# A change to a kernel

A Trainium2 kernel in raw Bass. Each change is traced through the code before it is run; then its result is given, and at the end why.

## The inputs

From the reference program:

~~~python
kernel_name = 'mk_conv_attn_hybrid_d2_conv_nhwc768_r4_7e7bc7'
~~~

The reference program's inputs, by name, type and shape:

~~~text
x: float32 [8, 32, 32, 192]
L0_conv_qkv_w: float32 [192, 576]
L0_conv_qkv_b: float32 [576]
L0_conv_proj_w: float32 [192, 192]
L0_conv_proj_b: float32 [192]
L0_conv_rel_pos_h: float32 [63, 16]
L0_conv_rel_pos_w: float32 [63, 16]
L1_attn_Wq: float32 [192, 192]
L1_attn_bq: float32 [192]
L1_attn_Wk: float32 [192, 192]
L1_attn_bk: float32 [192]
L1_attn_Wv: float32 [192, 192]
L1_attn_bv: float32 [192]
L1_ffn_W1: float32 [16, 192, 192]
L1_ffn_b1: float32 [16, 192]
L1_ffn_W2: float32 [16, 192, 192]
L1_ffn_b2: float32 [16, 192]
L1_ffn_Wg: float32 [16, 192]
L1_ffn_bg: float32 [16]
~~~

## The kernel

This version passes the check below. Parts that the changes do not touch are left out, as marked.

~~~python
from contextlib import ExitStack
import concourse.bass as bass
import numpy as np
from concourse import mybir
F32 = mybir.dt.float32
F16 = mybir.dt.float16
I32 = mybir.dt.int32
ALU = mybir.AluOpType
ACT = mybir.ActivationFunctionType
AX = mybir.AxisListType
P = 128
B, HI, WI, C = 8, 32, 32, 192
L = HI * WI
T = B * L
NH, HD = 12, 16
GH = 4
NG = NH // GH
STEPS = B * NG
CC = C // 2
KT = L // P
QH = L // 512
VW = 2 * HD
REL = HI + WI
PAIR = 2 * L
ROUNDS = T // PAIR
NCH = 3
GROUPS = 32
MAXSCALE = 64.0
E_N = 16
def make_identity(nc, pool, ident, done):
    nc.gpsimd.memset(ident[:, :], 0.0).then_inc(done, 1)
# ... lines 32 to 38 stand in the diff
    KR = RH + (8 if rel else 0)
    NA = 2 if rel else 1
    MR = 64
    BLK = QH * KT
    UNITS = GH * KT
    HALVES = 2 * UNITS
    PER_BLK = HALVES // BLK
    MAXBLK = BLK - 3
    EARLY = PER_BLK * (BLK - MAXBLK)
    ITERS = STEPS // 2
    with ExitStack() as ctx:
        def sb(n, shape, dt):
            return ctx.enter_context(nc.sbuf_tensor(f"{name}_{n}", shape, dt))
        def sem(n):
            return ctx.enter_context(nc.semaphore(f"{name}_{n}"))
# ... lines 54 to 83 stand in the diff
        exped = sem("exped")
        pvdone = sem("pvdone")
        ring_full = sem("ring_full")
        ring_free = sem("ring_free")
        maxed = sem("maxed")
# ... lines 89 to 91 left out
        stored = [sem(f"stored{i}") for i in range(QH)]
        TERMS = ((0, 0), (0, 1), (1, 0)) if rel else ((0, 0), (0, 1), (1, 0), (1, 1))
        NLOAD = ((NA + 1) * 3 + NA * 3 + 2) if rel else 2 * 4 + 2
        NLOADM = 2 * (2 + 2 + 3) if rel else 2 * 2 * 4
        NROW = NA
        CONSTS = 16 * 2 * (11 if rel else 1)
        NREL = 6
        SCORES, PVS, HALFS = 2 * BLK, BLK, QH
        def jobs_of(u, first, last):
            after = [[] for _ in range(BLK + 1)]
            for blk in range(BLK):
# ... lines 103 to 105 left out
            if not (last and u == 1):
                after[MAXBLK].insert(2, ("rows",))
            after[KT + 2].append(("back", 0, 0))
            if not (first and u == 0):
                after[2].append(("back", -1, 1))
            if last and u == 1:
                after[BLK].append(("back", 0, 1))
            return after
        FIRST = [("max", j, 0) for j in range(HALVES)] + [("rows",)] + [("max", j, 1) for j in range(EARLY)]
        PROLOGUE = len(FIRST)
        def number(first, last):
            at, out = 0, []
# ... lines 118 to 126 left out
        JOBS_LAST, _ = number(False, True)
# ... lines 128 to 154 left out
        def _(pool):
            def load_terms(s, buf, n):
                at = slice(HD * n, HD * n + HD)
                for c in range(NA):
                    pool.dma_start(A[buf][c][at, :, :], qk(s, TERMS[n][0], 0)).then_inc(loaded[buf], 16)
                pool.dma_start(K[buf][at, :, :], qk(s, TERMS[n][1], 1)).then_inc(loaded[buf], 16)
            def load_rel(s, buf, c, half):
                w, h = QR + WI * half, RH + 4 * half
                pool.dma_start(A[buf][c][w:w + WI, :, :], rel_w(s, half)).then_inc(loaded[buf], 16)
                if half == 0:
                    pool.dma_start(A[buf][c][RH:RH + 8, :, :], RLH[s, c].rearrange("i (k h) t -> (i k) h t", h=GH))\
                        .then_inc(loaded[buf], 16)
            def load_values(s, buf, part):
                x = slice(KT // 2 * part, KT // 2 * part + KT // 2)
                pool.dma_start(V[buf][:, x, :, :], VN[s][:, x, :, :]).then_inc(loaded[buf], 16)
            def load_max_terms(s, buf, r, n):
                of = slice(64 * r + HD * n, 64 * r + HD * n + HD)
                pool.dma_start(AM[buf][0][of, :, :], qk_pair(s, TERMS[n][0], 0, r)).then_inc(loadedm[buf], 16)
                pool.dma_start(KM[buf][of, :, :], qk_pair(s, TERMS[n][1], 1, r)).then_inc(loadedm[buf], 16)
            def load_max_rel(s, buf, r, half):
                am, at = AM[buf][half], 64 * r
                if half == 1:
                    pool.dma_start(am[at:at + HD, :, :], qk_pair(s, 0, 0, r)).then_inc(loadedm[buf], 16)
                pool.dma_start(am[at + HD:at + HD + WI, :, :],
                               RL[s, 0].rearrange("(k r p) t -> r k p t", p=2, r=2)[r]).then_inc(loadedm[buf], 16)
                pool.dma_start(am[at + HD + WI:at + 64, :, :],
                               RLH[s].rearrange("x i (k r p) t -> i r x k (p t)", p=2, r=2)[0, r, 4 * half:4 * half + 4])\
                    .then_inc(loadedm[buf], 16)
            def load_maxima(s, buf, blk):
                if rel:
                    if blk == 0:
                        load_max_terms(s, buf, 0, 0)
                        load_max_terms(s, buf, 1, 0)
                    elif blk < 5:
                        load_max_rel(s, buf, blk % 2, (blk - 1) // 2)
                elif blk < 8:
                    load_max_terms(s, buf, blk % 2, blk // 2)
            def load(s, buf, blk):
                if rel:
                    if blk in (5, 6, 7):
                        load_terms(s, buf, blk - 5)
                    elif blk in (8, 9, 10, 11):
                        load_rel(s, buf, blk % 2, (blk - 8) // 2)
                elif blk in (8, 9, 10, 11):
                    load_terms(s, buf, blk - 8)
# ... lines 200 to 211 stand in the diff
                    pool.wait_ge(pvdone, s * PVS + blk + 2)
                    nc.gpsimd.sem_inc(paced, 1)
                    if not last:
                        load_maxima(s + 2, u, blk)
                    load(s + 1, 1 - u, blk)
# ... lines 217 to 221 left out
        def _(sp):
            def row_of_maxima(buf, free):
                sp.wait_ge(ring_free, free)
                for c in range(NA):
                    sp.dma_start(A[buf][c][R:R + 1, :, :].rearrange("o h (t q) -> o (h t) q", q=P), MT[:, :])\
                      .then_inc(mrow, 16)
            def rel_rows(s, buf, blk):
                c, kt, qh = blk % 2, blk % KT, blk // KT
                sp.wait_ge(scores, s * SCORES + 2 * (blk - 2) + 2)
                cols = slice(512 * qh, 512 * qh + 512)
                sp.dma_start(A[buf][c][RH:RH + 8, :, cols],
                             RLH[s, kt].rearrange("i (k h) t -> (i k) h t", h=GH)[:, :, cols]).then_inc(relrow[c], 16)
            def store(s, qh, base, n):
                sp.wait_ge(ring_free, base + n + 4)
                sp.dma_start(OD[s][:, 4 * qh:4 * qh + 4, :],
                             OS[:, qh, :, :].rearrange("p (t h) d -> p t (h d)", t=4)).then_inc(stored[qh], 16)
            for qh in range(QH):
                nc.sync.sem_inc(stored[qh], 16)
# ... lines 240 to 264 stand in the diff
                more = not (last and u == 1)
                if early is not None and u == 0 and not first:
                    early.tokens(sp, (i - 1) * early.per, ROUNDS * PAIR // P - (ITERS - 2) * early.per if last else early.per)
                for blk in range(BLK):
                    if rel and blk % KT < KT - 2:
                        rel_rows(s, u, blk + 2)
                    if early is not None and first and blk % 5 == 3:
                        sp.wait_ge(pvdone, s * PVS + blk + 2)
                        early.weights(sp, u, blk // 5)
                    if early is not None and last and u == 0 and blk == 6:
                        for qh in range(QH):
                            sp.wait_ge(stored[qh], 16 + 16 * 2 * NG)
                    if early is not None and last and u == 0 and blk in range(6, 12):
                        sp.wait_ge(pvdone, s * PVS + blk + 2)
                        early.attn(sp, OD, blk - 6)
                    if blk == 4 and not (first and u == 0):
                        store(s - 1, 1, base, back_number(jobs, u, -1, 1))
                    if blk == KT + 4:
# ... lines 283 to 294 left out
            for qh in range(QH):
                sp.wait_ge(stored[qh], 16 * STEPS + 16)
        @block.tensor
        def _(pe):
            def job(jn, j, base, slot, free, buf, halves, rows):
                pe.wait_ge(ring_free, base + free)
                if j[0] == "max":
                    r, half, p, qt, _ = max_of(j[1])
                    b = (buf + j[2]) % 2
                    at = slice(64 * r, 64 * r + MR)
                    mm = nc.tensor.matmul(psR[:, slot, :], AM[b][half][at, p, P * qt:P * qt + P],
                                          KM[b][at, p, 512 * half:512 * half + 512], start=True, stop=True)
                elif j[0] == "rows":
                    pe.wait_ge(maxed, rows + 1)
# ... lines 309 to 332 left out
            def step(i, u, jobs, base, first, last, slot, free):
# ... lines 334 to 337 left out
                for blk in range(BLK):
                    kt, qh = blk % KT, blk // KT
                    if blk == MAXBLK and not last:
                        pe.wait_ge(loadedm[u], i * (16 * NLOADM) + 32 * NLOADM)
# ... lines 342 to 344 left out
                    def some(part):
                        for jn, j in part:
                            job(jn, j, base, slot(jn), free(jn), u, halves, s + 1)
                    def last_pv():
                        if blk >= 1:
                            pv(u, blk - 1, blks, halves)
                        elif not (first and u == 0):
                            pv(1 - u, BLK - 1, blks - BLK, halves - QH)
# ... lines 353 to 357 left out
                if last and u == 1:
                    pv(u, BLK - 1, blks, halves)
                    for jn, j in jobs[u][BLK]:
                        job(jn, j, base, slot(jn), free(jn), u, halves, s + 1)
            pe.wait_ge(const_done, 2)
            if rel:
                pe.wait_ge(const_km[0], 16 * 6)
            pe.wait_ge(loadedm[0], 16 * NLOADM)
            for n, j in enumerate(FIRST):
                if n == HALVES + 1:
                    pe.wait_ge(loadedm[1], 16 * NLOADM)
                    if rel:
                        pe.wait_ge(const_km[1], 16 * 6)
# ... lines 371 to 373 left out
                step(0, u, JOBS_FIRST, BASE0, True, False, lambda n: first_slot(BASE0 + n), lambda n: n + 1)
            with pe.Fori(1, ITERS - 1) as i:
                for u in range(2):
                    step(i, u, JOBS, base_of(i), False, False, slot_of, slot_free)
            for u in range(2):
# ... lines 379 to 384 stand in the diff
                act.wait_ge(pvdone, s * PVS + KT * (qh + 1) + 2)
                if before is not None:
                    act.wait_ge(ring_free, before + 4)
                nc.scalar.copy(OT[:, qh, :], psO[:, :]).then_inc(otc, 1)
            def step(i, u, first, last, before):
                s = 2 * i + u
                for n in range(2 * BLK):
                    blk, pair = n // 2, n % 2
# ... lines 393 to 395 left out
                    nc.scalar.activation(PT[:, blk % 2, 2 * pair:2 * pair + 2, :], psS[:, b0:b0 + 2, :], ACT.Exp,
                                         scale=scale).then_inc(exped, 1)
                    if n == 1 and not (first and u == 0):
                        copy_out(s - 1, 1, before(u - 1, 1))
                    if n == 2 * KT + 1:
# ... lines 401 to 427 left out
        def _(dve):
            nc.vector.sem_inc(pvdone, 2)
            nc.vector.sem_inc(ring_free, 3)
            def job(jn, j, base, slot, buf, steps):
                dve.wait_ge(ring_full, base + jn + 1)
                if j[0] == "max":
                    r, half, p, qt, unit = max_of(j[1])
                    mx = MX[(buf + j[2]) % 2]
                    nc.vector.tensor_reduce(mx[:, unit, half:half + 1], psR[:, slot, :], AX.X, ALU.max)\
                        .then_inc(ring_free, 1)
                    if j[1] == HALVES - 1:
                        dve.wait_ge(ring_free, base + jn + 4)
                        nc.vector.tensor_tensor(MC[:, :], mx[:, :, 0], mx[:, :, 1], ALU.max).then_inc(maxed, 1)
                elif j[0] == "rows":
                    if steps is not None:
                        dve.wait_ge(mrow, steps * (16 * NROW) + 16 * NROW)
                    nc.vector.tensor_scalar(MT[:, :], psR[0:UNITS, slot, 0:P], -1.0 / MAXSCALE, None, ALU.mult)\
                        .then_inc(ring_free, 1)
                else:
                    qh, half = j[2], steps * QH + j[1] * QH + j[2]
                    o = psR[:, slot, :].rearrange("p (x v) -> p x v", v=VW)
                    dve.wait_ge(ring_free, base + jn + 3)
                    nc.vector.reciprocal(RC[:, :, :], o[:, :, HD:HD + 1]).then_inc(recips, 1)
                    dve.wait_ge(recips, half + 1)
                    dve.wait_ge(stored[qh], steps * 16 + (16 * j[1] + 16))
                    nc.vector.tensor_tensor(OS[:, qh, :, :], o[:, :, 0:HD], RC[:, :, :].to_broadcast([P, 4 * GH, HD]),
                                            ALU.mult).then_inc(ring_free, 1)
            for n, j in enumerate(FIRST):
# ... lines 456 to 459 left out
                        job(jn, j, base, slot(jn), u, 2 * i + u)
            for u in range(2):
                step(0, u, JOBS_FIRST, BASE0, lambda n: first_slot(BASE0 + n))
            with dve.Fori(1, ITERS - 1) as i:
                for u in range(2):
# ... lines 465 to 471 stand in the diff
    EPS = 1e-5
    with ExitStack() as ctx:
        def sb(n, shape, dt=F32):
            return ctx.enter_context(nc.sbuf_tensor(f"{name}_{n}", shape, dt))
        def ps(n, shape):
# ... lines 477 to 490 stand in the diff
        psR = ps("psR", [P, 4, 512])
        PROJ = [psV[:, 0, :], psV[:, 1, :], psR[:, 0, :], psR[:, 1, :]]
        wload = sem("wload")
        preset = sem("preset")
        xload = sem("xload")
        xnorm = sem("xnorm")
        qps = sem("qps")
        qf = sem("qf")
        vps = sem("vps")
# ... lines 500 to 511 stand in the diff
            D = sb("between", [CC, 4])
            D2 = sb("spread", [CC, 4])
            GM = sb("gmean", [CC, 4])
# ... lines 515 to 522 stand in the diff
            q2 = sem("q2")
            XS = range(0, HI, RX)
            BANKS = ([(g, hw, x0, 64 * g) for hw in range(2) for x0 in XS for g in range(2)] +
                     [(2, hw, x0, 64 * hw) for x0 in XS for hw in range(2)])
            dchain = sem("dchain")
            DC = 7
            gps = sem("gps")
# ... lines 530 to 542 stand in the diff
            MV = sb("meanvar", [P, NT, 2])
            VE = sb("variance", [P, NT])
            HALF = sb("half", [P, NT])
            RS = sb("rstd", [P, NT])
            ident = sb("ident", [P, P])
            made = sem("made")
            oload = sem("oload")
            xb = sem("xb")
            otp = sem("otp")
            ots = sem("ots")
            pps = sem("pps")
            x2 = sem("x2")
# ... lines 555 to 561 stand in the diff
        def rel_views(g, half, hw, x0, bank):
            src = psR[:, bank, :].rearrange("p (b x y) -> p b x y", b=2, x=RX)
            dst = RH[g][half][:, hw, :].rearrange("p (b h w) -> p b h w", b=2, h=HI)
            if hw == 0:
                return [dst[:, b, x0:x0 + RX, :] for b in range(2)], [src[:, b] for b in range(2)]
            return ([dst[:, b, :, x0:x0 + RX] for b in range(2)],
                    [src[:, b].rearrange("p x y -> p y x") for b in range(2)])
        block = ctx.enter_context(nc.Block())
        @block.sync
        def _(sp):
            for dst, src in ((WQK, W["wqk"].rearrange("(c p) n -> p c n", p=CC)),
                             (WV, W["wv"].rearrange("(c p) n -> p c n", p=CC)),
                             (SC, CONST["sc"])):
                sp.dma_start(dst[:], src).then_inc(wload, 16)
            with nc.allow_non_contiguous_dma(reason="biases, once"):
                sp.dma_start(BQK[:, :], W["bqk"].rearrange("(m p) -> p m", p=P)).then_inc(wload, 16)
            for t in range(2):
                sp.dma_start(BV2[:, C * t:C * t + C], W["bv"].rearrange("(o n) -> o n", o=1).to_broadcast([P, C]))\
                  .then_inc(wload, 16)
            if first:
                sp.dma_start(G[:, :], CONST["group"]).then_inc(wload, 16)
                sp.wait_ge(preset, 3)
                for r in range(2):
                    for h in range(GH):
                        for hw in range(2):
                            row = 64 * r + HD * h
                            with nc.allow_non_contiguous_dma(reason="a small table, once"):
                                sp.dma_start(RT[row:row + HD, hw, :, h], W["relT"][hw]).then_inc(wload, 16)
            else:
                sp.dma_start(WP[:], W["proj_w"].rearrange("(c p) n -> p c n", p=CC)).then_inc(wload, 16)
                sp.dma_start(BP[:, :], W["proj_b"].rearrange("(o n) -> o n", o=1).to_broadcast([P, C]))\
                  .then_inc(wload, 16)
            nc.sync.sem_inc(qkst, 16)
            nc.sync.sem_inc(vst, 16)
            nc.sync.sem_inc(rst if first else x2st, 16)
            def store_half(j, m, half):
                sp.wait_ge((hi, lo)[half], j * NCH + m + 1 + half)
                nc.sync.sem_inc(gate, 1)
                for r in range(2):
                    kind, g = (2 * m + r) // NG, (2 * m + r) % NG
                    dst = QK.rearrange("(b g) i k c t -> b g i k c t", g=NG)[bass.ds(2 * j, 2), g, half, kind]
                    sp.dma_start(dst.rearrange("b c t -> c b t"), HL[half][64 * r:64 * r + 64, m, :]
                                 .rearrange("p (b t) -> p b t", b=2)).then_inc(qkst, 16)
            with sp.Fori(0, ROUNDS) as j:
                if not first:
                    for q in range(4):
                        sp.wait_ge(x2, j * NT + 4 * (q + 1) + 4)
                        nc.sync.sem_inc(gate, 1)
                        dst = X2[bass.ds(j * PAIR + q * 512, 512), :].rearrange("(t p) c -> p t c", p=P)
                        sp.dma_start(dst, X[:, 4 * q:4 * q + 4, :]).then_inc(x2st, 16)
                for m, half in ((0, 0), (0, 1), (1, 0), (1, 1), (2, 0)):
                    store_half(j, m, half)
                    if first and m == 1:
                        sp.dma_start(Q2[64:P, half, :], HL[half][0:64, 1, :]).then_inc(q2, 16)
                sp.wait_ge(vt, j * (NT // 2) + NT // 2 + 2)
                nc.sync.sem_inc(gate, 1)
                for b in range(2):
                    for g in range(NG):
                        sp.dma_start(VN[j * (2 * NG) + (b * NG + g)],
                                     VT[:, b * KT:b * KT + KT, GH * g:GH * g + GH, :]).then_inc(vst, 16)
                if first:
                    for g in range(NG):
                        sp.wait_ge(rlo, j * NR + (2 * NR // NG, NR)[g // 2] + 4)
                        nc.sync.sem_inc(gate, 1)
                        for half in range(2):
                            for b in range(2):
                                s = j * (2 * NG) + (b * NG + g)
                                sp.dma_start(RLH[s].rearrange("x i c t -> i x c t")[half],
                                             RH[g][half][:, 0, b * L:b * L + L]).then_inc(rst, 16)
                                sp.dma_start(RL[s, half], RH[g][half][:, 1, b * L:b * L + L]).then_inc(rst, 16)
                        if g == NG // 2:
# ... lines 633 to 644 stand in the diff
            if first:
                nc.gpsimd.memset(RT[:, :, :, :], 0.0).then_inc(preset, 1)
            else:
                make_identity(nc, pool, ident, made)
            pool.wait_ge(wload, NW)
            pool.wait_ge(preset, 3 if first else 2)
            with pool.Fori(0, ROUNDS) as j:
                if first:
                    pool.wait_ge(xnorm, j * PIECES + 1)
                    nc.gpsimd.sem_inc(gate, 1)
                    src = IN[:, bass.ds(j * PAIR, PAIR)].rearrange("(c p) t -> p c t", p=CC)
                    pool.dma_start(X[:, :, :], src).then_inc(xload, 16)
                    pool.wait_ge(dchain, j * DC + DC)
                    nc.gpsimd.tensor_tensor(RS[:, :], VE[:, :], HALF[:, :], ALU.pow).then_inc(rsq, 1)
                else:
                    pool.wait_ge(x2st, j * 64 + 16)
                    pool.wait_ge(xnorm, j * PIECES + 1)
                    nc.gpsimd.sem_inc(gate, 1)
                    for b in range(2):
                        for g in range(NG):
                            pool.dma_start(O[:, KT * b:KT * b + KT, GH * HD * g:GH * HD * g + GH * HD],
                                           ON[j * (2 * NG) + (b * NG + g)])\
                                .then_inc(oload, 16)
                    pool.dma_start(X[:, :, :], IN[bass.ds(j * PAIR, PAIR), :].rearrange("(t p) c -> p t c", p=P))\
                        .then_inc(xload, 16)
                    pool.wait_ge(xload, j * 16 + 16)
                    nc.gpsimd.tensor_tensor(X[:, :, :], X[:, :, :], BP[:, :].rearrange("p (o c) -> p o c", o=1)
                                            .to_broadcast([P, NT, C]), ALU.add).then_inc(xb, 1)
                    for q in range(NT // 4):
# ... lines 674 to 679 stand in the diff
            if first:
                pe.wait_ge(split, 2)
            else:
                pe.wait_ge(made, 2)
            def group_mean(n, j, src):
                pe.wait_ge(dchain, j * DC + (2, 6)[n])
                nc.tensor.matmul(psR[0:CC, n, 0:4], G[:, :], src, start=True, stop=True).then_inc(gps, 1)
            def turn_attn(i, j):
                if i == 0:
                    pe.wait_ge(oload, j * 96 + 96)
                    pe.wait_ge(qf, j * (4 * NCH) + 2)
                    pe.wait_ge(vt, j * (NT // 2) + 2)
                pe.wait_ge(ots, j * NT + i + 1)
                for c in range(2):
                    mm = nc.tensor.transpose(psQ[0:CC, i % 2, P * c:P * c + P], O[:, i, CC * c:CC * c + CC], ident[:, :])
# ... lines 695 to 701 left out
            def turn_x(i, j):
                pe.wait_ge(xm, j * NT + i + 1)
                if i >= 2:
                    pe.wait_ge(xnorm, j * NT + i)
                for c in range(2):
                    mm = nc.tensor.transpose(psR[0:CC, 2 + i % 2, P * c:P * c + P], XM[:, i, CC * c:CC * c + CC],
                                             ident[:, :])
                mm.then_inc(xtp, 1)
            def round_of(j, last):
# ... lines 711 to 722 left out
                for m in range(NCH):
                    for q in range(PAIR // 512):
                        if first and m == 0 and q % 2 == 0:
                            pe.wait_ge(xnorm, j * PIECES + (q + 3))
                        pe.wait_ge(qf, j * (4 * NCH) + (n + 1))
# ... lines 728 to 747 left out
                if first:
                    for n in range(0, NR, 2):
                        if n == 0:
                            pe.wait_ge(hi, j * NCH + 1)
                            pe.wait_ge(lo, j * NCH + 2)
                        if n == 2 * NR // NG:
                            pe.wait_ge(q2, j * 32 + 32)
                            pe.wait_ge(hi, j * NCH + 2)
                            pe.wait_ge(lo, j * NCH + 3)
# ... lines 757 to 783 left out
        def _(act):
            nc.scalar.sem_inc(qf, 2)
            act.wait_ge(wload, NW)
            if first:
                nc.scalar.copy(RTS[0][:, :, :, :], RT[:, :, :, :]).then_inc(split, 1)
# ... lines 789 to 791 left out
            with act.Fori(0, ROUNDS) as j:
# ... lines 793 to 808 left out
                act.wait_ge(lo, j * NCH + 1)
                if first:
                    act.wait_ge(rlo, j * NR + 4)
                for m in range(NCH + 1):
                    for q in range(PAIR // 512 if m < NCH else 0):
                        act.wait_ge(qps, j * (4 * NCH) + (n + 1))
                        nc.scalar.activation(QF[:, m, 512 * q:512 * q + 512], psQ[:, n % 2, :], ACT.Identity,
                                             bias=BQK[:, m:m + 1], scale=1.0).then_inc(qf, 1)
                        n += 1
                    if m == 1:
                        act.wait_ge(qkst, j * 192 + 16)
                    if m > 0:
                        act.wait_ge(qf, j * (4 * NCH) + (4 * m + 2))
                        nc.scalar.activation(HL[0][:, m - 1, :], QF[:, m - 1, :], ACT.Identity,
                                             scale=SC[:, m - 1:m]).then_inc(hi, 1)
                if first:
                    act.wait_ge(rst, j * 384 + 16)
# ... lines 826 to 832 left out
        def _(dve):
            nc.vector.memset(VT[:, :, :, :], 1.0).then_inc(preset, 1)
# ... lines 835 to 878 left out
            def residual_and_norm(j):
                dve.wait_ge(xb, j + 1)
                for q in range(NT // 4 + 1):
                    tiles = range(4 * q, 4 * q + 4)
                    at = j * (3 * NT // 4) + 3 * q
                    if q < NT // 4:
                        for t in tiles:
                            dve.wait_ge(pps, j * NT + (t + 1))
                            nc.vector.tensor_tensor(X[:, t, :], PROJ[t % 4][:, 0:C], X[:, t, :], ALU.add).then_inc(x2, 1)
# ... lines 888 to 891 left out
                        dve.wait_ge(st, at + 1)
# ... lines 893 to 896 left out
                        dve.wait_ge(st, at + 2)
                        nc.vector.tensor_scalar(VE[:, 4 * q:4 * q + 4], MV[:, 4 * q:4 * q + 4, 1], EPS, None, ALU.add)\
                            .then_inc(st, 1)
                    if q > 0:
                        dve.wait_ge(rsq, j * (NT // 4) + q)
                        for t in range(4 * q - 4, 4 * q):
                            nc.vector.tensor_scalar(XM[:, t, :], X[:, t, :], MV[:, t, 0:1], RS[:, t:t + 1],
                                                    ALU.subtract, ALU.mult).then_inc(xm, 1)
            def low_half(j, m, tokens=slice(0, PAIR)):
                dve.wait_ge(hi, j * NCH + m + 1)
                dve.wait_ge(qkst, j * 192 + 16)
                half = nc.vector.scalar_tensor_tensor(HL[1][:, m, tokens], QF[:, m, tokens], SC[:, m:m + 1],
# ... lines 909 to 913 left out
            def round_of(j, last):
# ... lines 915 to 922 left out
                dve.wait_ge(vst, j * 96 + 16)
                for n in range(NT // 2):
# ... lines 925 to 929 left out
                    nc.vector.tensor_tensor(
                        VT[:, 2 * n:2 * n + 2, :, 0:HD].rearrange("p t h d -> p (t h) d"),
                        psV[:, n % 2, 0:2 * C].rearrange("p (x d) -> p x d", d=HD),
                        BV2[:, :].rearrange("p (x d) -> p x d", d=HD), ALU.add).then_inc(vt, 1)
                if not first:
                    low_half(j, 1)
                else:
                    for n, (g, hw, x0, _) in enumerate(BANKS):
                        if n % 4 == 3 and n // 4 < PAIR // 512:
                            at = 512 * (n // 4)
# ... lines 940 to 942 left out
                        high, _ = rel_views(g, 0, hw, x0, n % 4)
# ... lines 944 to 961 left out
CM = C + 2
EMPTY = 1 << 20
def route(nc, name, early, ON, WG, BG, X3, SLOTS, TR, IXA):
    NT = PAIR // P
    EPS = 1e-5
    with ExitStack() as ctx:
        def sb(n, shape, dt=F32):
            return ctx.enter_context(nc.sbuf_tensor(f"{name}_{n}", shape, dt))
        def ps(n, shape):
            return ctx.enter_context(nc.psum_tensor(f"{name}_{n}", shape, F32))
        def sem(n):
            return ctx.enter_context(nc.semaphore(f"{name}_{n}"))
        XR = early.X
        Os = [early.O, sb("attn", [P, 2, NG, KT, GH * HD])]
        XT = sb("xT", [CC, 2, PAIR])
# ... lines 977 to 979 left out
        HALF = sb("half", [P, NT, 1])
# ... lines 981 to 997 left out
        TRI = sb("before", [P, P])
        ONE = sb("ones", [P, P])
        ident = sb("ident", [P, P])
# ... lines 1001 to 1022 left out
        oload = [early.ol, sem("oload")]
# ... lines 1024 to 1039 left out
        NM = 4
# ... lines 1041 to 1045 left out
        def _(sp):
# ... lines 1047 to 1052 left out
            sp.dma_start(BGs[:, :], BG.rearrange("(o n) -> o n", o=1).to_broadcast([P, E_N])).then_inc(wload, 16)
# ... lines 1054 to 1064 left out
            sp.wait_ge(x3st, ROUNDS * 16)
        @block.gpsimd
        def _(pool):
# ... lines 1068 to 1078 left out
            nc.gpsimd.iota(IDF[:, :], [[P, ROUNDS * NT]], base=0, channel_multiplier=1, **exact).then_inc(made, 1)
# ... lines 1080 to 1103 left out
            pool.wait_ge(scat, ROUNDS * 16 * NT)
# ... lines 1105 to 1108 left out
        def _(pe):
# ... lines 1110 to 1114 left out
            def logits(r):
                pe.wait_ge(x3, r + 1)
                for t in range(NT):
# ... lines 1118 to 1120 left out
                    for c in range(2):
                        at = 2 * P * (t % 2) + P * c
# ... lines 1123 to 1146 left out
            pe.wait_ge(ch, ROUNDS * CH)
# ... lines 1148 to 1151 left out
            nc.tensor.transpose(psC[0:1, 0:P], TL[:, :], ident[:, :]).then_inc(fin, 1)
            pe.wait_ge(fin, 19)
            nc.tensor.transpose(psK[:, 0:NTILE], SLF[:, :], ident[0:NTILE, 0:NTILE]).then_inc(fin, 1)
        @block.scalar
        def _(act):
# ... lines 1157 to 1165 left out
        def _(dve):
            dve.wait_ge(made, NMADE)
            dve.wait_ge(early.xl, early.XDONE)
            nc.vector.tensor_copy(IDI[:, :], IDF[:, :]).then_inc(ids, 1)
            def normalise(r):
                X, at = XR[:, tiles(r), :], r * NM
# ... lines 1172 to 1180 left out
                dve.wait_ge(nm, at + 1)
# ... lines 1182 to 1184 left out
                dve.wait_ge(nm, at + 2)
                if r >= 1:
                    dve.wait_ge(rsq, r)
                nc.vector.tensor_copy(X[:, :, C:C + 1], MV[:, :, 0:1]).then_inc(nm, 1)
                nc.vector.tensor_scalar(VE[:, :, :], MV[:, :, 1:2], EPS, None, ALU.add).then_inc(nm, 1)
            def choose(r):
# ... lines 1191 to 1195 left out
                X = XR[:, tiles(r), :]
# ... lines 1197 to 1237 left out
            def step(at, ins):
                ins.then_inc(fin, 1)
                dve.wait_ge(fin, at)
# ... lines 1241 to 1262 left out
def experts(nc, name, X3, W, wl, WDONE, TLs, IXA, OUT):
# ... lines 1264 to 1267 left out
    with ExitStack() as ctx:
        def sb(n, shape, dt=F32):
            return ctx.enter_context(nc.sbuf_tensor(f"{name}_{n}", shape, dt))
        def ps(n, shape):
            return ctx.enter_context(nc.psum_tensor(f"{name}_{n}", shape, F32))
        def sem(n):
            return ctx.enter_context(nc.semaphore(f"{name}_{n}"))
# ... lines 1275 to 1277 left out
        XM = sb("xm", [P, 2, C])
# ... lines 1279 to 1282 left out
        ident = sb("ident", [P, P])
# ... lines 1284 to 1292 left out
        xm = sem("xm")
# ... lines 1294 to 1304 left out
        def _(pool):
# ... lines 1306 to 1338 left out
        def _(pe):
# ... lines 1340 to 1351 left out
            for i in range(1):
                ex = [None] * UN
                for k in range(UN + 3):
                    n = i * UN
                    if k < UN:
                        pe.wait_ge(xm, n + (k + 1))
# ... lines 1358 to 1376 left out
        def _(act):
# ... lines 1378 to 1400 left out
        def _(dve):
# ... lines 1402 to 1405 left out
            for i in range(1):
                n = i * UN
                for k in range(UN + 4):
                    if k < UN:
# ... lines 1410 to 1412 left out
                        nc.vector.tensor_scalar(XM[:, p, :], XG[:, q, 0:C], XG[:, q, C:C + 1], XG[:, q, C + 1:CM],
                                                ALU.subtract, ALU.mult).then_inc(xm, 1)
                    if k >= 4:
                        m = k - 4
                        dve.wait_ge(yp, n + (m + 1 + 2))
# ... lines 1418 to 1423 stand in the diff
    WDONE = 16 * 6
    def __init__(self, nc, ctx, X2, weights):
        self.X = ctx.enter_context(nc.sbuf_tensor("f_x", [P, T // P, CM], F32))
        self.W = [ctx.enter_context(nc.sbuf_tensor(f"f_w{i}", [CC + 1, 2, E_N, C], F32)) for i in (1, 2)]
        self.O = ctx.enter_context(nc.sbuf_tensor("f_attn", [P, 2, NG, KT, GH * HD], F32))
        self.xl = ctx.enter_context(nc.semaphore("f_xl"))
        self.ol = ctx.enter_context(nc.semaphore("f_ol"))
        self.wl = ctx.enter_context(nc.semaphore("f_wl"))
        self.X2, self.given = X2, weights
    def tokens(self, sp, t0, n):
        sp.dma_start(self.X[:, bass.ds(t0, n), 0:C],
                     self.X2[bass.ds(t0 * P, n * P), :].rearrange("(t p) c -> p t c", p=P)).then_inc(self.xl, 16)
    def attn(self, sp, OD, n):
        sp.dma_start(self.O[:, n // NG, n % NG, :, :], OD[n]).then_inc(self.ol, 16)
    def weights(self, sp, i, part):
        w, (wt, bias) = self.W[i], self.given[i]
        if part < 2:
            sp.dma_start(w[0:CC, part], wt.rearrange("(c p) e n -> c p e n", p=CC)[part]).then_inc(self.wl, 16)
        else:
            sp.dma_start(w[CC:CC + 1, 1], bias.rearrange("(o e) n -> o e n", o=1)).then_inc(self.wl, 16)
def hybrid_block(nc, a, out):
    def dram(n, shape, dt=F32):
        return nc.dram_tensor(n, shape, dt, kind=DRAM_KIND).ap()
    QK1 = dram("qk1", (STEPS, 2, 2, GH * HD, L), F16)
    RL1 = dram("rel1", (STEPS, 2, P, L), F16)
    RLH1 = dram("relh1", (STEPS, KT, 2, 4 * GH, L), F16)
    VN1 = dram("v1", (STEPS, P, KT, GH, VW))
    O1 = dram("attn1", (STEPS, P, KT, GH * HD))
    X2 = dram("x2", (T, C))
    QK2 = dram("qk2", (STEPS, 2, 2, GH * HD, L), F16)
    VN2 = dram("v2", (STEPS, P, KT, GH, VW))
    O2 = dram("attn2", (STEPS, P, KT, GH * HD))
# ... lines 1456 to 1472 stand in the diff
def constants():
    t = np.arange(L)
    onehot = np.zeros((REL + 2, L), np.float16)
    onehot[t // WI, t] = 1
    onehot[HI + t % WI, t] = 1
    onehot[REL] = MAXSCALE
    c = np.arange(CC)
    n = C // GROUPS
    group = ((c[:, None] // n == c[None, :] // n) / n).astype(np.float32)
    rows = np.arange(NCH)[None, :] * P + np.arange(P)[:, None]
    sc1 = np.where(rows < C, 1.0, HD ** -0.5).astype(np.float32)
    return {"onehot": onehot, "group": group, "sc1": sc1, "sc2": np.ones((P, NCH), np.float32)}
def kernel(**inputs):
    import concourse.bacc as _bacc
    from concourse.bass_utils import run_bass_kernel_spmd as _run
    i = {k: np.asarray(v) for k, v in inputs.items()}
    x = i["x"].reshape(T, C)
    qkv_w, qkv_b = i["L0_conv_qkv_w"], i["L0_conv_qkv_b"]
    given = {
        "x": x, "xT": x.T,
        "c_wqk": qkv_w[:, :2 * C], "c_bqk": qkv_b[:2 * C], "c_wv": qkv_w[:, 2 * C:], "c_bv": qkv_b[2 * C:],
        "relT": np.stack([i["L0_conv_rel_pos_h"][::-1].T, i["L0_conv_rel_pos_w"][::-1].T]),
        "proj_w": i["L0_conv_proj_w"], "proj_b": i["L0_conv_proj_b"],
        "a_wqk": np.concatenate([i["L1_attn_Wq"], i["L1_attn_Wk"]], 1),
        "a_bqk": np.concatenate([i["L1_attn_bq"], i["L1_attn_bk"]]),
        "a_wv": i["L1_attn_Wv"], "a_bv": i["L1_attn_bv"],
# ... lines 1499 to 1513 left out
~~~

## The check

Each version is built for the chip and then run in the instruction-level simulator with its race detector on. The run must end, and the outputs must be finite and agree with the reference within bounds. A version can fail by a data race, a semaphore race, a deadlock, NaN or inf, wrong values, a read of memory that it has not written, or a refusal by the build. The simulator fills memory that was never written with NaN and refuses most reads of bytes that still belong to an earlier tile. The race detector takes semaphore waits and drains, with what follows from them, as order. Queue order serves between TensorE's matmuls and transposes, except in the row-tile case below; on another engine it does not order a compute instruction's write after an earlier compute instruction's read, whatever the distance. It also counts as data races, when nothing orders them, two engines on one PSUM bank and 32-partition quadrant, reads included; two matmuls from different row tiles of one tiling mode into one bank and quadrant; and two Pool instructions in which different Q7 cores both read or both write the same 16 partitions, the cores being counted from each operand's start partition. A wait on an engine's compute instruction covers its earlier compute instructions. Most reads of SBUF or PSUM bytes last written under another tensor's name are refused, padding included.

## Change 1, to the kernel above

~~~diff
--- before.py
+++ after.py
@@ -32,7 +32,7 @@
     pool.wait_ge(done, 1)
     nc.gpsimd.affine_select(out=ident[:, :], in_=ident[:, :], compare_op=ALU.not_equal, fill=1.0,
                             base=0, pattern=[[-1, P]], channel_multiplier=1).then_inc(done, 1)
-def attention(nc, name, rel, scale, QK, RL, RLH, VN, OD, onehot_dram, early=None):
+def attention(nc, name, rel, scale, QK, RL, RLH, VN, OD, onehot_dram, head, early=None):
     QR = (3 if rel else 4) * HD
     R = QR + (2 * WI if rel else 0)
     RH = R + 1
@@ -54,30 +54,27 @@
         if rel:
             A = [[sb(f"qrows{i}_{c}", [KR, GH, L], F16) for c in range(NA)] for i in range(2)]
             K = [sb(f"krows{i}", [KR, GH, L], F16) for i in range(2)]
-            AM = [[sb(f"qmax{i}_{h}", [P, 2, L], F16) for h in range(2)] for i in range(2)]
-            KM = [sb(f"kmax{i}", [P, 2, L], F16) for i in range(2)]
+            AM = [head.AM, [sb(f"qmax1_{h}", [P, 2, L], F16) for h in range(2)]]
         else:
             A = [[sb(f"qrows{i}", [KR, GH, L], F16)] for i in range(2)]
             K = [sb(f"krows{i}", [KR, GH, L], F16) for i in range(2)]
-            AM = [[sb(f"qmax{i}", [P, 2, L], F16)] * 2 for i in range(2)]
-            KM = [sb(f"kmax{i}", [P, 2, L], F16) for i in range(2)]
+            AM = [head.AM, [sb("qmax1", [P, 2, L], F16)] * 2]
+        KM = [head.KM, sb("kmax1", [P, 2, L], F16)]
         V = [sb(f"v{i}", [P, KT, GH, VW], F32) for i in range(2)]
         PT = sb("probs", [P, 2, GH, 512], F32)
-        MX = [sb(f"halfmax{i}", [P, UNITS, 2], F32) for i in range(2)]
-        MC = sb("rowmax", [P, UNITS], F32)
-        MT = sb("rowmaxT", [UNITS, P], F16)
+        MX = [head.MX, sb("halfmax1", [P, UNITS, 2], F32)]
+        MC, MT, ident = head.MC, head.MT, head.ident
         OT = sb("outT", [P, QH, 512], F32)
         RC = sb("recip", [P, 4 * GH, 1], F32)
         OS = sb("out", [P, QH, 4 * GH, HD], F32)
-        ident = sb("ident", [P, P], F32)
         psS = ctx.enter_context(nc.psum_tensor(f"{name}_psS", [P, 4, 512], F32))
         psR = ctx.enter_context(nc.psum_tensor(f"{name}_psR", [P, 3, 512], F32))
         psO = ctx.enter_context(nc.psum_tensor(f"{name}_psO", [P, 512], F32))
         const_done = sem("const_done")
         const_dma = sem("const_dma")
-        const_km = [sem(f"const_km{i}") for i in range(2)]
+        const_km = [head.const_km, sem("const_km1")]
         loaded = [sem(f"loaded{i}") for i in range(2)]
-        loadedm = [sem(f"loadedm{i}") for i in range(2)]
+        loadedm = [head.loadedm, sem("loadedm1")]
         relrow = [sem(f"relrow{c}") for c in range(2)]
         mrow = sem("mrow")
         scores = sem("scores")
@@ -200,12 +197,13 @@
                 if blk in (12, 13):
                     load_values(s, buf, blk - 12)
             make_identity(nc, pool, ident, const_done)
-            for blk in range(BLK):
-                load_maxima(0, 0, blk)
-            for blk in range(BLK):
+            for blk in range(12):
                 load(0, 0, blk)
             for blk in range(BLK):
                 load_maxima(1, 1, blk)
+            head.wait_projected(pool)
+            for blk in range(12, BLK):
+                load(0, 0, blk)
             pool.wait_ge(ring_free, HALVES + 4)
             def step(s, u, last):
                 for blk in range(BLK):
@@ -240,25 +238,24 @@
             def every(rows, n):
                 k, t = rows.shape
                 return rows.rearrange("k (o t) -> k o t", o=1).to_broadcast([k, n, t])
-            for i in range(2 if rel else 0):
-                for r in range(2):
-                    at = 64 * r + HD
-                    sp.dma_start(KM[i][at:at + WI, :, :], every(onehot_dram[HI:REL, :], 2)).then_inc(const_km[i], 16)
-                    for half in range(2):
-                        cols = slice(512 * half, 512 * half + 512)
-                        sp.dma_start(KM[i][at + WI:64 * r + 64, :, cols],
-                                     every(onehot_dram[16 * half:16 * half + 16, cols], 2)).then_inc(const_km[i], 16)
-            sp.wait_ge(loadedm[0], 16 * NLOADM)
+            for r in range(2 if rel else 0):
+                at = 64 * r + HD
+                sp.dma_start(KM[1][at:at + WI, :, :], every(onehot_dram[HI:REL, :], 2)).then_inc(const_km[1], 16)
+                for half in range(2):
+                    cols = slice(512 * half, 512 * half + 512)
+                    sp.dma_start(KM[1][at + WI:64 * r + 64, :, cols],
+                                 every(onehot_dram[16 * half:16 * half + 16, cols], 2)).then_inc(const_km[1], 16)
             for i in range(2):
                 if rel:
                     kh = bass.AP(onehot_dram.tensor, onehot_dram.offset, [[L, 4], [4 * L + P, KT], [1, P]])
                     for half in range(2):
                         w, h = QR + WI * half, RH + 4 * half
                         sp.dma_start(K[i][w:w + WI, :, :], every(onehot_dram[HI:REL, :], GH)).then_inc(const_dma, 16)
-                        for head in range(GH):
-                            sp.dma_start(K[i][h:h + 4, head, :].rearrange("k (x t) -> k x t", t=P), kh)\
+                        for hd in range(GH):
+                            sp.dma_start(K[i][h:h + 4, hd, :].rearrange("k (x t) -> k x t", t=P), kh)\
                               .then_inc(const_dma, 16)
                 sp.dma_start(K[i][R:R + 1, :, :], every(onehot_dram[REL:REL + 1, :], GH)).then_inc(const_dma, 16)
+            head.wait_projected(sp)
             row_of_maxima(0, HALVES + 4)
             def step(i, u, jobs, base, first, last):
                 s = 2 * i + u
@@ -379,6 +376,7 @@
                 step(ITERS - 1, u, JOBS_LAST, base_of(ITERS - 1), False, True, slot_of, slot_free)
         @block.scalar
         def _(act):
+            head.wait_projected(act)
             nc.scalar.sem_inc(exped, 2)
             nc.scalar.sem_inc(otc, 1)
             def copy_out(s, qh, before):
@@ -465,7 +463,7 @@
                     step(i, u, JOBS, base_of(i), slot_of)
             for u in range(2):
                 step(ITERS - 1, u, JOBS_LAST, base_of(ITERS - 1), slot_of)
-def project(nc, name, first, IN, W, CONST, QK, VN, RL=None, RLH=None, ON=None, X2=None):
+def project(nc, name, first, IN, W, CONST, QK, VN, head, RL=None, RLH=None, ON=None, X2=None):
     NT = PAIR // P
     assert NCH == 3
     RX = 8
@@ -477,14 +475,27 @@
             return ctx.enter_context(nc.psum_tensor(f"{name}_{n}", shape, F32))
         def sem(n):
             return ctx.enter_context(nc.semaphore(f"{name}_{n}"))
+        def stored():
+            return [sb(f"half{i}", [P, NCH, PAIR], F16) for i in range(2)], sb("v", [P, NT, NH, VW])
+        if not first:
+            HL, VT = stored()
+            X = sb("x", [P, NT, C])
         XN = sb("xnT", [CC, 2, PAIR])
         QF = sb("qk", [P, NCH, PAIR])
-        HL = [sb(f"half{i}", [P, NCH, PAIR], F16) for i in range(2)]
-        VT = sb("v", [P, NT, NH, VW])
+        if first:
+            X = sb("xT", [CC, 2, PAIR])
+        else:
+            O = sb("attn", [P, NT, C])
+            XM = sb("xm", [P, NT, C])
         WQK = sb("wqk", [CC, 2, 2 * C])
         WV = sb("wv", [CC, 2, C])
+        BV2 = sb("bv", [P, 2 * C])
+        if first:
+            RT = sb("relT", [P, 2, 2 * HI - 1, GH])
+            RTS = [sb(f"relThalf{i}", [P, 2, 2 * HI - 1, GH], F16) for i in range(2)]
+        if first:
+            HL, VT = stored()
         BQK = sb("bqk", [P, NCH])
-        BV2 = sb("bv", [P, 2 * C])
         SC = sb("sc", [P, NCH])
         psQ = ps("psQ", [P, 2, 512])
         psV = ps("psV", [P, 2, 512])
@@ -500,12 +511,10 @@
         vt = sem("vt")
         hi = sem("hi")
         lo = sem("lo")
-        qkst = sem("qkst")
-        vst = sem("vst")
+        qkst, vst = head.qkst, head.vst
         rsq = sem("rsq")
         gate = sem("gate")
         if first:
-            X = sb("xT", [CC, 2, PAIR])
             G = sb("groupmean", [CC, CC])
             ST = sb("stats", [CC, 4, 2, 6])
             MV = sb("meanvar", [CC, 4, 2])
@@ -515,8 +524,6 @@
             VE = sb("variance", [CC, 4])
             HALF = sb("half", [CC, 4])
             RS = sb("rstd", [CC, 4])
-            RT = sb("relT", [P, 2, 2 * HI - 1, GH])
-            RTS = [sb(f"relThalf{i}", [P, 2, 2 * HI - 1, GH], F16) for i in range(2)]
             split = sem("split")
             RH = [[sb(f"rel{g}_{i}", [P, 2, PAIR], F16) for i in range(2)] for g in range(NG)]
             Q2 = sb("lastQueries", [P, 2, PAIR], F16)
@@ -530,13 +537,10 @@
             rps = sem("rps")
             rhi = sem("rhi")
             rlo = sem("rlo")
-            rst = sem("rst")
+            rst = head.xst
             NR = NG * 2 * (HI // RX)
         else:
-            O = sb("attn", [P, NT, C])
-            X = sb("x", [P, NT, C])
             OTs = sb("attnT", [CC, 2, 2, P])
-            XM = sb("xm", [P, NT, C])
             WP = sb("wproj", [CC, 2, C])
             BP = sb("bproj", [P, C])
             ST = sb("stats", [P, NT, 6])
@@ -555,7 +559,7 @@
             st = sem("st")
             xm = sem("xm")
             xtp = sem("xtp")
-            x2st = sem("x2st")
+            x2st = head.xst
         LAG = 12
         PIECES = 4 if first else NT
         NW = 16 * (6 + (1 + 2 * GH * 2 if first else 2))
@@ -633,12 +637,6 @@
                             store_half(j, NCH - 1, 1)
                 else:
                     store_half(j, NCH - 1, 1)
-            sp.wait_ge(qkst, ROUNDS * 192 + 16)
-            sp.wait_ge(vst, ROUNDS * 96 + 16)
-            if first:
-                sp.wait_ge(rst, ROUNDS * 384 + 16)
-            else:
-                sp.wait_ge(x2st, ROUNDS * 64 + 16)
         @block.gpsimd
         def _(pool):
             nc.gpsimd.memset(HALF[:, :], -0.5).then_inc(preset, 1)
@@ -674,6 +672,7 @@
                         pool.wait_ge(st, j * (3 * NT // 4) + (3 * q + 3))
                         nc.gpsimd.tensor_tensor(RS[:, 4 * q:4 * q + 4], VE[:, 4 * q:4 * q + 4],
                                                 HALF[:, 4 * q:4 * q + 4], ALU.pow).then_inc(rsq, 1)
+            head.load(pool)
         @block.tensor
         def _(pe):
             pe.wait_ge(wload, NW)
@@ -1418,6 +1417,62 @@
                         dve.wait_ge(free, n + (m + 1))
                         nc.vector.tensor_tensor(Y[:, m % NB, :], psY[:, m % 2, 0:C], XG[:, m % NB, 0:C], ALU.add)\
                             .then_inc(ys, 1)
+class Head:
+    def __init__(self, nc, ctx, name, rel, QK, RL, RLH, onehot):
+        def sb(n, shape, dt):
+            return ctx.enter_context(nc.sbuf_tensor(f"{name}_{n}", shape, dt))
+        def sem(n):
+            return ctx.enter_context(nc.semaphore(f"{name}_{n}"))
+        self.rel, self.QK, self.RL, self.RLH, self.onehot = rel, QK, RL, RLH, onehot
+        self.AM = [sb(f"qmax0_{h}", [P, 2, L], F16) for h in range(2)] if rel else [sb("qmax0", [P, 2, L], F16)] * 2
+        self.KM = sb("kmax0", [P, 2, L], F16)
+        self.MX = sb("halfmax0", [P, GH * KT, 2], F32)
+        self.MC = sb("rowmax", [P, GH * KT], F32)
+        self.MT = sb("rowmaxT", [GH * KT, P], F16)
+        self.ident = sb("ident", [P, P], F32)
+        self.loadedm = sem("loadedm0")
+        self.const_km = sem("const_km0")
+        self.qkst, self.vst, self.xst = sem("qkst"), sem("vst"), sem("xst")
+        self.X_ROUND = 384 if rel else 64
+    def wait_projected(self, engine):
+        engine.wait_ge(self.qkst, ROUNDS * 192 + 16)
+        engine.wait_ge(self.vst, ROUNDS * 96 + 16)
+        engine.wait_ge(self.xst, ROUNDS * self.X_ROUND + 16)
+    def load(self, pool):
+        def pair(part, kind, r):
+            return self.QK[0, part, kind].rearrange("(r p d) t -> r d p t", p=2, r=2)[r]
+        def every(rows, n):
+            k, t = rows.shape
+            return rows.rearrange("k (o t) -> k o t", o=1).to_broadcast([k, n, t])
+        KM, onehot = self.KM, self.onehot
+        pool.wait_ge(self.qkst, 192 + 16)
+        pool.wait_ge(self.vst, 96 + 16)
+        if not self.rel:
+            for n, (a, k) in enumerate(((0, 0), (0, 1), (1, 0), (1, 1))):
+                for r in range(2):
+                    of = slice(64 * r + HD * n, 64 * r + HD * n + HD)
+                    pool.dma_start(self.AM[0][of, :, :], pair(a, 0, r)).then_inc(self.loadedm, 16)
+                    pool.dma_start(KM[of, :, :], pair(k, 1, r)).then_inc(self.loadedm, 16)
+            return
+        for r in range(2):
+            at = 64 * r + HD
+            pool.dma_start(KM[at:at + WI, :, :], every(onehot[HI:REL, :], 2)).then_inc(self.const_km, 16)
+            for half in range(2):
+                cols = slice(512 * half, 512 * half + 512)
+                pool.dma_start(KM[at + WI:64 * r + 64, :, cols], every(onehot[16 * half:16 * half + 16, cols], 2))\
+                    .then_inc(self.const_km, 16)
+        pool.wait_ge(self.xst, 384 + 16)
+        for r in range(2):
+            at = 64 * r
+            pool.dma_start(KM[at:at + HD, :, :], pair(0, 1, r)).then_inc(self.loadedm, 16)
+            for half in range(2):
+                am = self.AM[half]
+                pool.dma_start(am[at:at + HD, :, :], pair(0, 0, r)).then_inc(self.loadedm, 16)
+                pool.dma_start(am[at + HD:at + HD + WI, :, :],
+                               self.RL[0, 0].rearrange("(k r p) t -> r k p t", p=2, r=2)[r]).then_inc(self.loadedm, 16)
+                pool.dma_start(am[at + HD + WI:at + 64, :, :],
+                               self.RLH[0].rearrange("x i (k r p) t -> i r x k (p t)", p=2, r=2)
+                               [0, r, 4 * half:4 * half + 4]).then_inc(self.loadedm, 16)
 class Early:
     per = 6
     XDONE = 16 * (STEPS // 2 - 1)
@@ -1456,17 +1511,21 @@
     X3 = dram("x3", (T, CM))
     SLOTS = dram("slots", (LIST, 1), I32)
     const = {"group": a["group"], "sc": a["sc1"]}
-    project(nc, "p1", True, a["xT"], {"wqk": a["c_wqk"], "bqk": a["c_bqk"], "wv": a["c_wv"], "bv": a["c_bv"],
-                                      "relT": a["relT"]}, const, QK1, VN1, RL=RL1, RLH=RLH1)
-    attention(nc, "a1", True, 1.0, QK1, RL1, RLH1, VN1, O1, a["onehot"])
+    with ExitStack() as ctx:
+        head = Head(nc, ctx, "h1", True, QK1, RL1, RLH1, a["onehot"])
+        project(nc, "p1", True, a["xT"], {"wqk": a["c_wqk"], "bqk": a["c_bqk"], "wv": a["c_wv"], "bv": a["c_bv"],
+                                          "relT": a["relT"]}, const, QK1, VN1, head, RL=RL1, RLH=RLH1)
+        attention(nc, "a1", True, 1.0, QK1, RL1, RLH1, VN1, O1, a["onehot"], head)
     const = {"group": a["group"], "sc": a["sc2"]}
-    project(nc, "p2", False, a["x"], {"wqk": a["a_wqk"], "bqk": a["a_bqk"], "wv": a["a_wv"], "bv": a["a_bv"],
-                                      "proj_w": a["proj_w"], "proj_b": a["proj_b"]}, const, QK2, VN2, ON=O1, X2=X2)
     with ExitStack() as ctx:
+        head = Head(nc, ctx, "h2", False, QK2, None, None, a["onehot"])
+        project(nc, "p2", False, a["x"], {"wqk": a["a_wqk"], "bqk": a["a_bqk"], "wv": a["a_wv"], "bv": a["a_bv"],
+                                          "proj_w": a["proj_w"], "proj_b": a["proj_b"]}, const, QK2, VN2, head,
+                ON=O1, X2=X2)
         early = Early(nc, ctx, X2, ((a["w1"], a["b1"]), (a["w2"], a["b2"])))
         TR = ctx.enter_context(nc.sbuf_tensor("f_tileExpert", [1, P], I32))
         IXA = ctx.enter_context(nc.sbuf_tensor("f_slotsAll", [P, NTILE], I32))
-        attention(nc, "a2", False, 1.0 / float(np.sqrt(C)), QK2, None, None, VN2, O2, a["onehot"], early)
+        attention(nc, "a2", False, 1.0 / float(np.sqrt(C)), QK2, None, None, VN2, O2, a["onehot"], head, early)
         route(nc, "r", early, O2, a["wg"], a["bg"], X3, SLOTS, TR, IXA)
         experts(nc, "e", X3, early.W, early.wl, early.WDONE, TR, IXA, out)
 DRAM_KIND = "Internal"
~~~

### Trace

1. Hunks in order.
 - `attention` takes `head`.
 - `AM[0]`, `KM[0]`, `MX[0]`, `MC`, `MT`, `ident`, `const_km[0]` and `loadedm[0]` come from `head`. `AM[1]`, `KM[1]` and `MX[1]` ("halfmax1") stay local.
 - The Pool prologue drops `load_maxima(0, 0, …)`, loads blocks 0–11 of step 0, then the maxima of step 1, then calls `head.wait_projected(pool)`, then blocks 12–15.
 - SP drops the constants of `KM[0]` and the wait on `loadedm[0]`, renames a loop variable to `hd`, and waits for the projection before `row_of_maxima`.
 - ACT waits for the projection first.
 - `project` reorders its SBUF tensors, takes `qkst`, `vst` and `xst` from `head`, loses SP's final waits, and ends the Pool stream with `head.load(pool)`.
 - New class `Head`; `hybrid_block` opens a context around each project/attention pair.

2. Counts on `head.loadedm`. With `rel`, `NLOADM = 2 * (2 + 2 + 3)` = 14. `head.load` issues per r one KM load and three loads for each of two halves, 7, so 14 in all. Without `rel` it is 4 terms × 2 r × 2 = 16, against `2 * 2 * 4` = 16. `const_km` gets 2 × 3 = 6, against `16 * 6`. All three agree.

3. Contents of `head.load`. `QK[0, part, kind]` holds 64 rows, `(r p d)` with d = 16, giving [16, 2, 1024] for r. The destination `am[at:at + HD]` has 16 rows, `RL` fills 32 (k 32) and `RLH` fills 16. Together 64 rows per r. The RL and RLH patterns are those of `load_max_rel`. SWDGE from Pool is an allowed issuer for plain copies. Shapes close.

4. Can `pool.wait_ge(self.qkst, 192 + 16)` be met by increments of round 1? Round 0 gives 6 `store_half` calls × 2 × 16 = 192, plus 16 from `sem_inc`. Round 1's stores wait for `hi` and `lo`, written after `act.wait_ge(qkst, j * 192 + 16)` and `dve.wait_ge(qkst, j * 192 + 16)`, which at j = 1 is 208. So round 0 is complete before any round 1 increment. `vst`: 6 × 16 = 96, guarded by `dve.wait_ge(vst, j * 96 + 16)`. `xst` with `rel`: 3·2·2·2·16 = 384, guarded by `act.wait_ge(rst, j * 384 + 16)`. The wait is unambiguous, as far as the printed lines show.

5. DRAM reads before the whole projection is done. Steps 0 and 1 belong to round 0 (`j * (2 * NG)` is 6 at round 1). Pool has waited for 208 and, with `rel`, 400. Later rounds write other entries. `load_values` in blocks 12 and 13 and SP's `rel_rows` come after `wait_projected`. DRAM ordering closes.

6. Deadlock? The final values are 4·192+16 = 784, 4·96+16 = 400 and 4·384+16 = 1552 (or 272), exactly what SP's four rounds produce. SP has issued all of them before leaving the project block. The waits can be met.

7. Space of the first projection: XN 16384, QF 24576, X 16384, HL 24576, VT 24576, weights and BV2 6144, RT and RTS 4032, RH 49152, Q2 8192, small ones under 2 KiB, head 13440. About 190 KB against about 208 KiB. It fits. `Early` is allocated after the second projection has freed its tensors, as before the change. Route and experts carry 9344 more bytes of head; their totals depend on left-out lines.

8. The removed SP waits held the block open until the stores had finished reading HL, VT and RH (X in the second projection). Now those DMAs may be in flight while attention writes SBUF. A completion semaphore is the only order on a DMA; the Trainium skill's DMA page says later DMAs on one engine's queue do not imply earlier ones finished. So each attention tensor must be placed against the stored ones. Offsets after head, taken in order of allocation for `p1`: XN 0–16384, QF –40960, X –57344, WQK –60416, WV –61952, BV2 –63488, RT –65504, RTS –67536, HL[0] 67552–79840, HL[1] 79840–92128, VT –116704.

9. Attention `a1`: four A of 8192 to 32768; two K to 49152; AM[1] 2 × 4096 to 57344; KM[1] to 61440; V 2 × 4096 to 69632; PT 16384 to 86016; MX[1] 86016–86272; OT, RC, OS after. Pool's early A, K, AM[1], KM[1] loads and SP's constants end at 61440, below 67552. No collision there. V comes after Pool's `wait_projected`. PT and OT are written by ACT after its own wait.

10. RC and OS are written by DVE, in "back" jobs. These need a PE transpose of OT, which ACT copied after `head.wait_projected(act)`. Ordered transitively.

11. MX[1] at 86016 lies inside HL[1], byte 6176 of it, which is m = 1 (4096–8192). Who writes it first? `FIRST` ends with `("max", j, 1) for j in range(EARLY)`. BLK = 16, HALVES = 64, PER_BLK = 4, MAXBLK = 13, so EARLY = 12. For them `mx = MX[(buf + j[2]) % 2]` is MX[1] with buf 0, and DVE runs `tensor_reduce(mx[:, unit, half:half + 1], …)` in the prologue.

12. Does anything order this write after the last round's store from HL[1], m = 1? DVE waits for `ring_full` from PE. PE at n = 65 waits for `loadedm[1]` and `const_km[1]`. The first is incremented by `load_maxima(1, 1, blk)`, issued before `head.wait_projected(pool)`; the second by SP DMAs issued before `head.wait_projected(sp)`. The ring itself turns between PE and DVE only. The prologue's "rows" job takes no `mrow` wait if its `steps` is None; the call is left out, but `row_of_maxima(0, …)` of SP reads that job's output, so the job cannot wait for it. DVE has no `wait_projected`, and the hunks add none to left-out lines.

13. Could the last round inside `project` cover it? The store of m = 1, half 1, in round 3 raises `qkst` toward 784. ACT and DVE waits reach only 3·192+16 = 592 at j = 3, and Pool's reach 208. The q2 wait covers the copy into Q2, a different DMA. The 784 wait exists only on Pool, SP and ACT in attention. So the DMA read of HL[1] and the DVE write of MX[1] are unordered.

14. Second pair: HL, VT and X take 0–61440. `Early.X`, 49664 bytes, and `Early.W` to 98816 cover them; both are filled by SP after its wait. `Early.O` ends at 111104, so A, K, AM[1], KM[1] and MX[1] lie above the stored tensors. Only completed loads and engine-only tensors lie there. That pair is clean.

15. Weighing: counts, shapes, DRAM order and most overlays close. The one that does not is DVE's early write of `halfmax1` over HL[1] of the first projection, with the store's read ordered by no wait. It rests on sequential placement of tensors and on the block's end not waiting for DMAs, which the removed waits suggest. In time the store has probably ended, so values would likely be right, but the detector goes by order. The forecast is a data race in the first attention's prologue.

Verdict before the run: it fails with a data race (chance of passing: 27 in 100).

### Result

The version passed the check. It also gave the right result on a Trainium2 chip.

## Why change 1 passed

A near version failed with a data race:

~~~text
RaceCondition: Single-core race (core 0)
WRITE(a2_krows0) without proper synchronization with prior op READ(p2_x) that updates h2_xst to 256, but this WRITE only waited on h2_xst >= 208. Both are SDMA packets (numbered per (queue, engine) ring, over the whole run, in the order their producers registered them): prior is packets on HWDGE queue of SP (qSPDynamicHW) engines 0,1,2,3,4,5,6,7,8,9,10,11,12,13,14,15 (#687 on engine 0); current is packets on HWDGE queue of SP (qSPDynamicHW) engines 0,1,2,3 (#707 on engine 0): the two DMAs spray these bytes over their engines differently (or the simulator does not know which engine moves which  [cut]
[cut]
~~~

From that version to this one:

~~~diff
--- before.py
+++ after.py
@@ -476,4 +476,9 @@
         def sem(n):
             return ctx.enter_context(nc.semaphore(f"{name}_{n}"))
+        def stored():
+            return [sb(f"half{i}", [P, NCH, PAIR], F16) for i in range(2)], sb("v", [P, NT, NH, VW])
+        if not first:
+            HL, VT = stored()
+            X = sb("x", [P, NT, C])
         XN = sb("xnT", [CC, 2, PAIR])
         QF = sb("qk", [P, NCH, PAIR])
@@ -489,6 +494,6 @@
             RT = sb("relT", [P, 2, 2 * HI - 1, GH])
             RTS = [sb(f"relThalf{i}", [P, 2, 2 * HI - 1, GH], F16) for i in range(2)]
-        HL = [sb(f"half{i}", [P, NCH, PAIR], F16) for i in range(2)]
-        VT = sb("v", [P, NT, NH, VW])
+        if first:
+            HL, VT = stored()
         BQK = sb("bqk", [P, NCH])
         SC = sb("sc", [P, NCH])
@@ -536,5 +541,4 @@
             NR = NG * 2 * (HI // RX)
         else:
-            X = sb("x", [P, NT, C])
             OTs = sb("attnT", [CC, 2, 2, P])
             WP = sb("wproj", [CC, 2, C])
~~~

`project` now ends without waiting for its stores, so whatever attention writes before `head.wait_projected` must miss the stored tensors or be ordered otherwise.

In the second pair, `HL, VT = stored()` and `X = sb("x", [P, NT, C])` come first and fill bytes 0 to 61440 after the head. `Early`'s X and W cover those bytes, and SP fills them after its wait. The near version had X later, at about 120.9 to 133.1 KB, where `a2_krows0` falls. SP's constant load wrote it knowing only `h2_xst >= 208`, while a store of `p2_x` raised it to 256. The message names this pair.

In the first pair the tight place is MX[1], at 86016 to 86272 inside HL[1], m = 1. DVE writes it in the prologue. Likely `pe.wait_ge(q2, j * 32 + 32)` protects it. SP issues the Q2 copies after the m = 1 stores of the same half, and by the DMA page's rule for k both run on all 16 engines (64 partitions). That page says a later descriptor's completion on one engine's queue means the earlier ones have finished reading. So q2 = 128 in round 3 covers those reads. The order from PE to DVE then follows through `ring_full`. No run isolates this.

The trace in hindsight. Step 13 went wrong: "the q2 wait covers the copy into Q2, a different DMA". It assumed that a wait on a later DMA says nothing of an earlier one. Step 8 had blurred the same rule. The DMA page grants that an earlier read has finished when a later descriptor completes, per engine and queue. The hazard here is a store's read of SBUF.

The printed code shows the rest. `store_half(j, m, half)` comes before `sp.dma_start(Q2[64:P, half, :], HL[half][0:64, 1, :])` on SP, each DMA has 64 rows outermost, and PE waits for the full count of 128 in the last round. Step 12 looked for an order only inside attention, so its "ring itself turns between PE and DVE only" missed what PE had already waited for in `project`.

The offsets of steps 9 and 14 recount correctly, and step 14 rightly clears the second pair. Step 15's race is not a second fault of the passing version.

To carry over. When a change drops the final waits on stores and reuses their SBUF, place each new tensor written before the moved wait in bytes. For an overlaid store, check whether a later DMA on the same queue and the same engines was waited for in full, since that covers the store's read of SBUF.
